# A change to a kernel

A Trainium2 kernel in Tile for eight cores. Each change is traced through the code before it is run; then its result is given, and at the end why.

## The reference

~~~python
import numpy as np
import jax
import jax.numpy as jnp
def _softmax(x, axis=-1):
    return jax.nn.softmax(x, axis=axis)
def _gelu(x):
    return jax.nn.gelu(x, approximate=True)
def _silu(x):
    return jax.nn.silu(x)
def _sigmoid(x):
    return jax.nn.sigmoid(x)
def _layernorm(x, axis=-1, eps=1e-05):
    m = jnp.mean(x, axis=axis, keepdims=True)
    v = jnp.var(x, axis=axis, keepdims=True)
    return (x - m) / jnp.sqrt(v + eps)
def _scatter_add(tgt, idx, src, axis=0):
    return tgt.at[idx].add(src)
def _segment_sum(src, seg, n):
    return jax.ops.segment_sum(src, seg, n)
kernel_name = 'mk_macaron_d1_jaxref_r4_4761e6'
def setup_float32(seed: int=0):
    np.random.seed(seed)
    _w = jnp.asarray
    def _L0_attn_setup():
        import jax, jax.numpy as jnp
        import numpy as np
        H = 256
        B_SZ = 4
        L = 512
        key = jax.random.key(0)
        ks = jax.random.split(key, 7)
        s_in = 1.0 / np.sqrt(H)
        x = jax.random.normal(ks[0], (B_SZ, L, H), dtype=jnp.float32)
        W_proj = jax.random.uniform(ks[1], (4 * H, H), minval=-s_in, maxval=s_in, dtype=jnp.float32)
        W_delta = jax.random.uniform(ks[2], (H, H), minval=-s_in, maxval=s_in, dtype=jnp.float32)
        b_delta = jax.random.uniform(ks[3], (H,), minval=-s_in, maxval=s_in, dtype=jnp.float32)
        A = 0.02 * jax.random.normal(ks[4], (1, 1, H), dtype=jnp.float32)
        Bp = 0.02 * jax.random.normal(ks[5], (1, H, 1), dtype=jnp.float32)
        D = jnp.ones((1,), dtype=jnp.float32)
        return {'x': x, 'W_proj': W_proj, 'A': A, 'Bp': Bp, 'D': D, 'W_delta': W_delta, 'b_delta': b_delta}
    _L0_attn_in = _L0_attn_setup()
    def _L0_ffn_setup():
        import math
        import jax, jax.numpy as jnp
        import numpy as np
        CAPACITY_FACTOR = 1.25
        key = jax.random.key(0)
        ks = jax.random.split(key, 5)
        B, S, H, F, E = (4, 1024, 256, 256, 32)
        scale_in = 1.0 / math.sqrt(H)
        scale_mid = 1.0 / math.sqrt(F)
        return {'x': jax.random.normal(ks[0], (B, S, H), dtype=jnp.float32), 'w_router': jax.random.normal(ks[1], (H, E), dtype=jnp.float32) * scale_in, 'w_gate': jax.random.normal(ks[2], (E, H, F), dtype=jnp.float32) * scale_in, 'w_up': jax.random.normal(ks[3], (E, H, F), dtype=jnp.float32) * scale_in, 'w_down': jax.random.normal(ks[4], (E, F, H), dtype=jnp.float32) * scale_mid}
    _L0_ffn_in = _L0_ffn_setup()
    _d = {'L0_attn_x': _L0_attn_in['x'], 'L0_attn_W_proj': _L0_attn_in['W_proj'], 'L0_attn_A': _L0_attn_in['A'], 'L0_attn_Bp': _L0_attn_in['Bp'], 'L0_attn_D': _L0_attn_in['D'], 'L0_attn_W_delta': _L0_attn_in['W_delta'], 'L0_attn_b_delta': _L0_attn_in['b_delta'], 'L0_ffn_w_router': _L0_ffn_in['w_router'], 'L0_ffn_w_gate': _L0_ffn_in['w_gate'], 'L0_ffn_w_up': _L0_ffn_in['w_up'], 'L0_ffn_w_down': _L0_ffn_in['w_down']}
    _x0 = _d['L0_attn_x']
    _d['L0_attn_x'] = jax.random.normal(jax.random.fold_in(jax.random.key(0), 1), (8, 2048, 256), dtype=_x0.dtype)
    del _x0
    return _d
def reference_float32(L0_attn_x, L0_attn_W_proj, L0_attn_A, L0_attn_Bp, L0_attn_D, L0_attn_W_delta, L0_attn_b_delta, L0_ffn_w_router, L0_ffn_w_gate, L0_ffn_w_up, L0_ffn_w_down):
    def _L0_attn_ref(x, W_proj, A, Bp, D, W_delta, b_delta):
        import jax, jax.numpy as jnp
        import numpy as np
        H = 256
        B_SZ = 4
        L = 512
        h = x.shape[-1]
        proj = x @ W_proj.T
        delta, Bs, Cs, residual = jnp.split(proj, 4, axis=-1)
        delta = jax.nn.softplus(delta @ W_delta.T + b_delta)
        A1 = A[0, 0]
        B1 = Bp[0, :, 0]
        dA = jnp.exp(delta * A1) * B1
        dB = jnp.cumsum(delta * B1, axis=1)
        uC = jnp.sum(x * Cs, axis=1, keepdims=True)
        Csum = jnp.sum(Cs, axis=1, keepdims=True)
        y = dA * uC + dB * Csum
        return y + residual * D
    def _L0_ffn_ref(x, w_router, w_gate, w_up, w_down):
        import math
        import jax, jax.numpy as jnp
        import numpy as np
        CAPACITY_FACTOR = 1.25
        B, S, H = x.shape
        E = w_gate.shape[0]
        T = B * S
        C = int(math.ceil(CAPACITY_FACTOR * T / E))
        xt = x.reshape(T, H)
        logits = xt @ w_router
        probs = jax.nn.softmax(logits, axis=-1)
        top1 = jnp.argmax(probs, axis=-1)
        gate = jnp.take_along_axis(probs, top1[:, None], axis=1)[:, 0]
        onehot = jax.nn.one_hot(top1, E, dtype=jnp.int32)
        pos = jnp.cumsum(onehot, axis=0)[jnp.arange(T), top1] - 1
        accepted = pos < C
        slot = jnp.where(accepted, top1 * C + pos, E * C)
        buf = jnp.zeros((E * C + 1, H), dtype=x.dtype).at[slot].set(xt)
        buf = buf[:E * C].reshape(E, C, H)
        g = jnp.einsum('ech,ehf->ecf', buf, w_gate)
        u = jnp.einsum('ech,ehf->ecf', buf, w_up)
        y = jnp.einsum('ecf,efh->ech', jax.nn.silu(g) * u, w_down)
        out_tok = y.reshape(E * C, H)[jnp.clip(slot, 0, E * C - 1)]
        out_tok = jnp.where(accepted[:, None], out_tok * gate[:, None], 0.0)
        return (xt + out_tok).reshape(B, S, H)
    x = L0_attn_x
    x = x + 0.5 * _L0_ffn_ref(_layernorm(x, axis=-1), L0_ffn_w_router, L0_ffn_w_gate, L0_ffn_w_up, L0_ffn_w_down)
    x = x + _L0_attn_ref(_layernorm(x, axis=-1), L0_attn_W_proj, L0_attn_A, L0_attn_Bp, L0_attn_D, L0_attn_W_delta, L0_attn_b_delta)
    x = x + 0.5 * _L0_ffn_ref(_layernorm(x, axis=-1), L0_ffn_w_router, L0_ffn_w_gate, L0_ffn_w_up, L0_ffn_w_down)
    return x
_drawn_inputs = setup_float32
def setup_float32(seed=0):
    import zlib
    import numpy as np
    out = dict(_drawn_inputs(seed))
    spreads = {}
    factors = {}
    for name, (base, spread) in spreads.items():
        noise = np.random.default_rng([zlib.crc32(name.encode()), seed]).standard_normal(out[name].shape)
        drawn = base * np.exp(spread * noise) if base else spread * noise
        out[name] = jnp.asarray(drawn.astype(out[name].dtype))
    for name, factor in factors.items():
        out[name] = (out[name] * factor).astype(out[name].dtype)
    return out
def setup_inputs():
    return {k: jnp.asarray(v).astype(jnp.bfloat16) for k, v in setup_float32(0).items()}
def reference(**inputs):
    out = reference_float32(**{k: v.astype(jnp.float32) for k, v in inputs.items()})
    return jax.tree.map(lambda v: v.astype(jnp.bfloat16), out)
~~~

## The kernel

This version passes the check below.

~~~python
import contextlib
import numpy as np
from concourse import mybir, bass
from concourse.libnrt import (
    PhysicalAddress,
    get_dma_mask_from_physical,
    logical_to_physical_core_id,
)
dt = mybir.dt
AF = mybir.ActivationFunctionType
ALU = mybir.AluOpType
AX = mybir.AxisListType
P, H, E, NT, L = 128, 256, 32, 16, 2048
NG, GT = 4, 4
CAP = 640
OV = 15
NB = 48
EPS = 1e-5
F32, BF, I32 = dt.float32, dt.bfloat16, dt.int32
ET = mybir.EngineType
def input_shard_spec():
    return {"L0_attn_x": (("core_a", "core_b", "hbm"), None, None)}
class K:
    pass
LNEXP = "natural_log_exp_and_others"
def load_consts(k):
    nc, cp = k.nc, k.cp
    ident = np.eye(P, dtype=np.float32)
    tri = np.triu(np.ones((P, P), np.float32), 1)
    rev = np.tile((E - np.arange(E)).astype(np.float32), (P, 1))
    pidx = np.arange(P, dtype=np.float32)[:, None]
    oio = np.tile(np.arange(OV, dtype=np.float32), (P, 1))
    eio = np.tile(np.arange(E, dtype=np.float32), (P, 1))
    packed = np.concatenate([ident, tri, rev, pidx, oio, eio], 1)
    c = nc.inline_tensor(np.ascontiguousarray(packed), "kconst")
    ct = cp.tile([P, packed.shape[1]], F32, name="ct")
    nc.scalar.dma_start(out=ct[:], in_=c[:, :])
    k.identf = ct[:, 0:P]
    k.rev = ct[:, 2 * P : 2 * P + E]
    k.pidx = ct[:, 2 * P + E : 2 * P + E + 1]
    q = 2 * P + E + 1
    k.oio = ct[:, q : q + OV]
    k.eio = ct[:, q + OV : q + OV + E]
    k.ident = cp.tile([P, P], BF, name="ident")
    nc.vector.tensor_copy(k.ident[:], ct[:, 0:P])
    k.tri = cp.tile([P, P], BF, name="tri")
    nc.vector.tensor_copy(k.tri[:], ct[:, P : 2 * P])
    k.ones = cp.tile([P, 512], BF, name="ones")
    nc.vector.memset(k.ones[:], 1.0)
    k.zero = cp.tile([P, GT * E], BF, name="zero")
    nc.vector.memset(k.zero[:], 0.0)
    k.nhalf = cp.tile([P, GT], F32, name="nhalf")
    nc.vector.memset(k.nhalf[:], -0.5)
    k.eps = cp.tile([P, 1], F32, name="eps")
    nc.vector.memset(k.eps[:], EPS)
    before = np.zeros((8, P, 8), np.float32)
    for r in range(8):
        before[r, :, :r] = 1.0
    btab = nc.inline_tensor(before, "kbefore")
    k.before = cp.tile([P, 8], F32, name="before")
    pid = nc.sync.partition_id()
    nc.sync.dma_start(
        out=k.before[:],
        in_=btab[bass.ds(pid, 1), :, :].rearrange("a p r -> (a p) r"),
    )
    wr = cp.tile([P, 2, E], BF, name="wr")
    nc.scalar.dma_start(
        out=wr[:], in_=k.ins["L0_ffn_w_router"].rearrange("(k p) e -> p k e", p=P)
    )
    k.wr = wr
def sp_dma(k, out, in_):
    d = k.nc.sync.dma_start(out=out, in_=in_)
    if k.sp_last is not None:
        after(k, d, k.sp_last)
    k.sp_last = d
def load_expert_weights(k, q):
    for e0 in (4 * q, 4 * q + 2):
        es = slice(e0, e0 + 2)
        for kk in range(2):
            rows = slice(kk * P, (kk + 1) * P)
            for s, name in ((2 * kk, "L0_ffn_w_gate"), (2 * kk + 1, "L0_ffn_w_up"), (4 + kk, "L0_ffn_w_down")):
                sp_dma(k, k.W[:, es, s, :], k.ins[name][es, rows, :].rearrange("e p f -> p e f"))
def load_blocks(k, f, q):
    xrows = f.xbuf[:, :].rearrange("(e r) h -> r e h", r=L)
    if q == 0:
        f.xbs = [k.sp.tile([P, 16, H], BF, name=n) for n in ("xlT", "dl")]
    sp_dma(k, f.xbs[q // 4][:, 4 * (q % 4) : 4 * (q % 4) + 4, :], xrows[0:P, 4 * q : 4 * q + 4, :])
def after(k, inst, prev):
    k.tc.add_manual_dep(
        inst.ins,
        prev.ins.name,
        mybir.DependencyInfo(mybir.DependencyClass.NoSync, mybir.DependencyReason.DATA),
        reason="phase order",
    )
def layernorm_group(k, src, g, dst, f=None):
    nc, sp = k.nc, k.sp
    st = sp.tile([P, GT, 6], F32, name="ln_st")
    mv = sp.tile([P, GT, 2], F32, name="ln_mv")
    for j in range(GT):
        nc.vector.bn_stats(st[:, j, :], src[:, g * GT + j, :])
        nc.vector.bn_aggr(mv[:, j, :], st[:, j, :])
    rstd = sp.tile([P, GT], F32, name="ln_rstd")
    ve = sp.tile([P, GT], F32, name="ln_ve")
    if f is None:
        nc.vector.tensor_scalar(ve[:], mv[:, :, 1], EPS, None, ALU.add)
        k.pows.append(nc.gpsimd.tensor_tensor(rstd[:], ve[:], k.nhalf[:], ALU.pow))
    else:
        ln = nc.scalar.activation(ve[:], mv[:, :, 1], AF.Ln, bias=k.eps[:])
        if k.behind is not None:
            after(k, ln, k.behind)
        nc.scalar.activation(rstd[:], ve[:], AF.Exp, scale=-0.5)
    nb = sp.tile([P, GT], F32, name="ln_nb")
    nc.vector.scalar_tensor_tensor(nb[:], mv[:, :, 0], -1.0, rstd[:], ALU.mult, ALU.mult)
    for j in range(GT):
        if j:
            nc.scalar.activation(
                dst[:, g * GT + j, 0:H],
                src[:, g * GT + j, :],
                AF.Identity,
                bias=nb[:, j : j + 1],
                scale=rstd[:, j : j + 1],
            )
        else:
            nc.vector.tensor_scalar(
                dst[:, g * GT + j, 0:H],
                src[:, g * GT + j, :],
                rstd[:, j : j + 1],
                nb[:, j : j + 1],
                ALU.mult,
                ALU.add,
            )
    if f is not None:
        ts = slice(g * GT, (g + 1) * GT)
        nc.vector.tensor_scalar(f.hs[:, ts], rstd[:], 0.5, 1.0, ALU.mult, ALU.add)
        nc.vector.tensor_scalar(f.hb[:, ts], nb[:], 0.5, None, ALU.mult)
def transpose_group(k, src, g, dst):
    nc = k.nc
    tp = k.pp.tile([P, 2, GT, P], BF, name="pA")
    for kk in range(2):
        for j in range(GT):
            nc.tensor.transpose(tp[:, kk, j, :], src[:, g * GT + j, kk * P : (kk + 1) * P], k.ident[:])
    nc.scalar.copy(dst, tp[:].rearrange("p k j t -> p k (j t)"))
def ffn_front_group(k, f, g):
    nc, sp = k.nc, k.sp
    layernorm_group(k, f.src, g, f.xn, f)
    xnT = sp.tile([P, 2, GT * P], BF, name="xnT")
    transpose_group(k, f.xn, g, xnT[:])
    lg = k.pp.tile([P, GT, E], F32, name="pB")
    for j in range(GT):
        for kk in range(2):
            nc.tensor.matmul(
                lg[:, j, :], lhsT=xnT[:, kk, j * P : (j + 1) * P], rhs=k.wr[:, kk, :], start=kk == 0, stop=kk == 1
            )
    ts = slice(g * GT, (g + 1) * GT)
    mx = sp.tile([P, GT], F32, name="mx")
    nc.vector.tensor_reduce(mx[:], lg[:], AX.X, ALU.max)
    nc.vector.tensor_tensor(f.ds[:, ts, :], lg[:], mx[:].unsqueeze(2).to_broadcast([P, GT, E]), ALU.subtract)
    sc = sp.tile([P, GT, E], F32, name="sc")
    revb = k.rev.unsqueeze(1).to_broadcast([P, GT, E])
    nc.vector.scalar_tensor_tensor(sc[:], f.ds[:, ts, :], 0.0, revb, ALU.is_equal, ALU.mult)
    nc.vector.tensor_reduce(f.fi[:, ts], sc[:], AX.X, ALU.max)
    nc.vector.tensor_tensor(
        f.oh[:, ts, :], revb, f.fi[:, ts].unsqueeze(2).to_broadcast([P, GT, E]), ALU.is_equal
    )
    rk = k.pp.tile([P, GT, E], F32, name="pC")
    oh = f.oh
    t0 = g * GT
    nc.tensor.matmul(
        rk[:].rearrange("p j e -> p (j e)"),
        lhsT=k.ident[:],
        rhs=k.zero[:],
        start=True,
        stop=False,
    )
    for t in range(t0):
        nc.tensor.matmul(
            rk[:],
            lhsT=k.ones[:, 0:P],
            rhs=oh[:, t, :].unsqueeze(1).to_broadcast([P, GT, E]),
            start=False,
            stop=False,
            skip_group_check=True,
        )
    for j in range(1, GT):
        for jj in range(j):
            nc.tensor.matmul(
                rk[:, j, :],
                lhsT=k.ones[:, 0:P],
                rhs=oh[:, t0 + jj, :],
                start=False,
                stop=False,
                skip_group_check=True,
            )
    nc.tensor.matmul(
        rk[:].rearrange("p j e -> p (j e)"),
        lhsT=k.tri[:],
        rhs=oh[:, ts, :].rearrange("p j e -> p (j e)"),
        start=False,
        stop=True,
    )
    rs = sp.tile([P, GT, E], F32, name="rs")
    nc.vector.tensor_tensor(rs[:], rk[:], oh[:, ts, :], ALU.mult)
    nc.vector.tensor_reduce(f.rank[:, ts], rs[:], AX.X, ALU.add)
    row = sp.tile([P, GT], F32, name="row")
    nc.vector.scalar_tensor_tensor(row[:], f.fi[:, ts], -float(L), f.rank[:, ts], ALU.mult, ALU.add)
    nc.vector.tensor_scalar(f.ri[:, ts], row[:], float(E * L), None, ALU.add)
    for j in range(GT):
        sc_i = nc.gpsimd.indirect_dma_start(
            out=f.xbuf[:, :],
            out_offset=bass.IndirectOffsetOnAxis(ap=f.ri[:, t0 + j : t0 + j + 1], axis=0),
            in_=f.xn[:, t0 + j, :],
            in_offset=None,
        )
        key = f"scatter{f.i}"
        k.tc.declare_no_dep(sc_i.ins, group=key, reason="each token has a row of its own")
        k.tc.add_to_no_dep_group(key, sc_i.ins)
def ffn_probs(k, f):
    nc, sp = k.nc, k.sp
    ex = sp.tile([P, NT, E], F32, name="sel")
    nc.scalar.activation(ex[:], f.ds[:], AF.Exp)
    se = sp.tile([P, NT], F32, name="se")
    nc.vector.tensor_reduce(se[:], ex[:], AX.X, ALU.add)
    f.gt = sp.tile([P, NT], F32, name="gt")
    nc.vector.reciprocal(f.gt[:], se[:])
def ffn_counts(k, f):
    nc, sp = k.nc, k.sp
    cnt = sp.tile([P, E], F32, name="cnt")
    cps = k.pp.tile([P, E], F32, name="pB")
    for t in range(NT):
        nc.tensor.matmul(cps[:], lhsT=k.ones[:, 0:P], rhs=f.oh[:, t, :], start=t == 0, stop=t == NT - 1)
    nc.vector.tensor_copy(cnt[:], cps[:])
    f.cnt = cnt
    every = sp.tile([P, 8, E], F32, name="every")
    with k.tc.collective(replica_groups=[list(range(8))], shared_outs=[every[:]], sems=1) as cc:
        inc = cc.remote_dma_broadcast_einops(every[:], cnt[:], remote_sem=cc.sems[0], repeat="R p e -> S p R e")
        cc.wait_inc(cc.sems[0], inc, acquire=[every[:]])
    f.every = every
def ffn_accept(k, f):
    nc, sp = k.nc, k.sp
    prv = sp.tile([P, 8, E], F32, name="prv")
    nc.vector.tensor_tensor(prv[:], f.every[:], k.before[:].unsqueeze(2).to_broadcast([P, 8, E]), ALU.mult)
    prior = sp.tile([P, E], F32, name="prior")
    nc.vector.tensor_reduce(prior[:], prv[:].rearrange("p r e -> p e r"), AX.X, ALU.add)
    room = sp.tile([P, E], F32, name="room")
    nc.vector.tensor_scalar(room[:], prior[:], -1.0, float(CAP), ALU.mult, ALU.add)
    f.na = sp.tile([P, E], F32, name=f"na{f.i}")
    nc.vector.scalar_tensor_tensor(f.na[:], room[:], 0.0, f.cnt[:], ALU.max, ALU.min)
def ffn_map(k, f, na):
    nc, sp = k.nc, k.sp
    c1 = sp.tile([P, E], I32, name="c1")
    nc.vector.tensor_scalar(c1[:], na[:], 127.0, None, ALU.add)
    c2 = sp.tile([P, E], I32, name="c2")
    nc.vector.tensor_scalar(c2[:], c1[:], 7, None, ALU.arith_shift_right)
    nb = sp.tile([P, E], F32, name="nb")
    nc.vector.tensor_scalar(nb[:], c2[:], -float(f.skip), 0.0, ALU.add, ALU.max)
    cum = sp.tile([P, E], F32, name="cum")
    nc.vector.tensor_tensor_scan(cum[:], k.ones[:, 0:E], nb[:], 0.0, ALU.mult, ALU.add)
    bb = sp.tile([P, E], F32, name=f"bb{f.i}")
    nc.vector.tensor_tensor(bb[:], cum[:], nb[:], ALU.subtract)
    f.tot = sp.tile([P, 1], I32, name=f"tot{f.i}")
    nc.vector.tensor_copy(f.tot[:], cum[:, E - 1 : E])
    def col(name):
        return sp.tile([P, 1], F32, name=name)
    done, eo, bo, no = sp.tile([P, E], F32, name="done"), col("eo"), col("bo"), col("no")
    nc.vector.scalar_tensor_tensor(done[:], cum[:], k.pidx, k.ones[:, 0:E], ALU.is_le, ALU.mult, accum_out=eo[:])
    dm = sp.tile([P, E], F32, name="dm")
    nc.vector.scalar_tensor_tensor(dm[:], done[:], 1.0, nb[:], ALU.mult, ALU.mult, accum_out=bo[:])
    dn = sp.tile([P, E], F32, name="dn")
    nc.vector.scalar_tensor_tensor(dn[:], k.eio, eo[:], na[:], ALU.is_equal, ALU.mult, accum_out=no[:])
    jo = col("jo")
    nc.vector.tensor_scalar(jo[:], k.pidx, bo[:], float(f.skip), ALU.subtract, ALU.add)
    vals = sp.tile([P, 3], F32, name="vals")
    nc.vector.scalar_tensor_tensor(vals[:, 0:1], eo[:], float(E), eo[:], ALU.is_lt, ALU.mult)
    nc.vector.scalar_tensor_tensor(vals[:, 1:2], eo[:], float(E), jo[:], ALU.is_lt, ALU.mult)
    lm = col("lm")
    nc.vector.scalar_tensor_tensor(lm[:], vals[:, 1:2], -float(P), no[:], ALU.mult, ALU.add)
    lm2 = col("lm2")
    nc.vector.tensor_scalar(lm2[:], lm[:], -1.0, 0.0, ALU.add, ALU.max)
    nc.vector.tensor_scalar(vals[:, 2:3], lm2[:], 127.0, None, ALU.min)
    dgv = sp.tile([P, 3, NB], BF, name="dgv")
    nc.vector.tensor_tensor(
        dgv[:],
        k.ident[:, 0:NB].unsqueeze(1).to_broadcast([P, 3, NB]),
        vals[:].unsqueeze(2).to_broadcast([P, 3, NB]),
        ALU.mult,
    )
    mp = k.pp.tile([P, 3, NB], F32, name="pB")
    nc.tensor.matmul(
        mp[:].rearrange("p a o -> p (a o)"),
        lhsT=k.ones[:, 0:P],
        rhs=dgv[:].rearrange("p a o -> p (a o)"),
        start=True,
        stop=True,
    )
    f.oe = sp.tile([P, NB], I32, name=f"oe{f.i}")
    nc.vector.tensor_copy(f.oe[:], mp[:, 0, :])
    i1 = sp.tile([P, NB], F32, name="i1")
    nc.vector.tensor_scalar(i1[:], mp[:, 2, :], k.pidx, None, ALU.min)
    i2 = sp.tile([P, NB], F32, name="i2")
    nc.vector.scalar_tensor_tensor(i2[:], mp[:, 1, :], float(P), i1[:], ALU.mult, ALU.add)
    f.orow = sp.tile([P, NB], I32, name=f"orow{f.i}")
    nc.vector.scalar_tensor_tensor(f.orow[:], mp[:, 0, :], float(L), i2[:], ALU.mult, ALU.add)
    f.bb = bb
def ffn_slots(k, f):
    nc, sp = k.nc, k.sp
    ohf = f.oh
    def pick(v, name):
        sel = sp.tile([P, NT, E], F32, name="sel")
        nc.vector.tensor_tensor(sel[:], ohf[:], v[:].unsqueeze(1).to_broadcast([P, NT, E]), ALU.mult)
        o = sp.tile([P, NT], F32, name=name)
        nc.vector.tensor_reduce(o[:], sel[:], AX.X, ALU.add)
        return o
    nt = pick(f.na, "nt")
    ob = pick(f.bb, "ob")
    acc = sp.tile([P, NT], F32, name="acc")
    nc.vector.tensor_tensor(acc[:], f.rank[:], nt[:], ALU.is_lt)
    b = sp.tile([P, NT], F32, name="sb")
    nc.vector.tensor_scalar(b[:], ob[:], float(P), float(P * (E - 1) * f.skip), ALU.mult, ALU.add)
    if f.skip:
        first = sp.tile([P, NT], F32, name="first")
        nc.vector.tensor_scalar(first[:], f.rank[:], float(P), None, ALU.is_lt)
        a = sp.tile([P, NT], F32, name="sa")
        nc.vector.tensor_scalar(a[:], f.fi[:], -float(P), float(P * E), ALU.mult, ALU.add)
        d = sp.tile([P, NT], F32, name="sd")
        nc.vector.tensor_tensor(d[:], a[:], b[:], ALU.subtract)
        nc.vector.tensor_tensor(d[:], d[:], first[:], ALU.mult)
        nc.vector.tensor_tensor(b[:], d[:], b[:], ALU.add)
    nc.vector.tensor_tensor(b[:], b[:], f.rank[:], ALU.add)
    f.slot = sp.tile([P, NT], I32, name=f"slot{f.i}")
    nc.vector.tensor_tensor(f.slot[:], b[:], acc[:], ALU.mult)
    gt = f.gt
    f.gate = sp.tile([P, NT], F32, name=f"gate{f.i}")
    nc.vector.scalar_tensor_tensor(f.gate[:], acc[:], 0.5, gt[:], ALU.mult, ALU.mult)
def ffn_experts(k, f):
    nc, sp, W = k.nc, k.sp, k.W
    yrows = f.ybuf[:, :].rearrange("(b p) h -> p b h", p=P)
    yos = [sp.tile([P, 16, H], BF, name=n) for n in ("cs", "xl")]
    for q in range(8):
        xb = f.xbs[q // 4][:, 4 * (q % 4) : 4 * (q % 4) + 4, :]
        yo = yos[q // 4][:, 4 * (q % 4) : 4 * (q % 4) + 4, :]
        for hf in range(2):
            e0 = 4 * q + 2 * hf
            tp = k.pp.tile([P, 2, 2, P], BF, name="pA")
            for b in range(2):
                for kk in range(2):
                    nc.tensor.transpose(tp[:, kk, b, :], xb[:, 2 * hf + b, kk * P : (kk + 1) * P], k.ident[:])
            xT = sp.tile([P, 2, 2, P], BF, name="xT")
            nc.vector.tensor_copy(xT[:], tp[:])
            gp = k.pp.tile([P, 2, 2, P], F32, name="pB")
            up = k.pp.tile([P, 2, 2, P], F32, name="pC")
            for dst, s in ((gp, 0), (up, 1)):
                for b in range(2):
                    for j in range(2):
                        for kk in range(2):
                            nc.tensor.matmul(
                                dst[:, b, j, :],
                                lhsT=W[:, e0 + b, 2 * kk + s, j * P : (j + 1) * P],
                                rhs=xT[:, kk, b, :],
                                start=kk == 0,
                                stop=kk == 1,
                            )
            si = sp.tile([P, 2, 2, P], BF, name="si")
            nc.scalar.activation(si[:], gp[:], AF.Silu)
            hT = sp.tile([P, 2, 2, P], BF, name="hT")
            nc.vector.tensor_tensor(hT[:], up[:], si[:], ALU.mult)
            yp = k.pp.tile([P, 2, H], F32, name="pD")
            for b in range(2):
                for j in range(2):
                    nc.tensor.matmul(
                        yp[:, b, :], lhsT=hT[:, b, j, :], rhs=W[:, e0 + b, 4 + j, :], start=j == 0, stop=j == 1
                    )
            ev = nc.scalar.copy(yo[:, 2 * hf : 2 * hf + 2, :], yp[:])
        nc.sync.dma_start(out=yrows[:, 4 * q : 4 * q + 4, :], in_=yo)
        if q % 2 == 1:
            ts = slice(q // 2 * GT, (q // 2 + 1) * GT)
            for t in range(ts.start, ts.stop):
                bs = nc.gpsimd.tensor_scalar(
                    f.base[:, t, :], f.src[:, t, :], f.hs[:, t : t + 1], f.hb[:, t : t + 1], ALU.mult, ALU.add
                )
                k.tc.add_manual_dep(
                    bs.ins,
                    ev.ins.name,
                    mybir.DependencyInfo(mybir.DependencyClass.NoSync, mybir.DependencyReason.DATA),
                    reason="phase order",
                )
def ffn_blocks(k, f, few, more):
    n = k.nc.values_load(f.tot[0:1, 0:1], min_val=0, max_val=E + OV)
    with k.tc.If(n > few) as cmp:
        blocks_unit(k, f, range(0, more))
        with k.tc.If(n > more):
            blocks_unit(k, f, range(more, OV if f.skip else E + OV))
    if few:
        with cmp.Else():
            blocks_unit(k, f, range(0, few))
def blocks_unit(k, f, todo):
    nc, sp, W = k.nc, k.sp, k.W
    ev, xb, xT, hh = {}, {}, {}, {}
    def head(o):
        ev[o] = nc.tensor.value_load(f.oe[0:1, o : o + 1], min_val=0, max_val=E - 1)
        xb[o] = k.yg.tile([P, H], BF, name="yg")
        nc.gpsimd.indirect_dma_start(
            out=xb[o][:],
            out_offset=None,
            in_=f.xbuf[:, :],
            in_offset=bass.IndirectOffsetOnAxis(ap=f.orow[:, o : o + 1], axis=0),
        )
    def first(o):
        tp = k.pp.tile([P, 2, P], BF, name="pA")
        for kk in range(2):
            nc.tensor.transpose(tp[:, kk, :], xb[o][:, kk * P : (kk + 1) * P], k.ident[:])
        xT[o] = sp.tile([P, 2, P], BF, name="xT")
        nc.vector.tensor_copy(xT[o][:], tp[:])
    def second(o):
        gu = k.pp.tile([P, 2, H], F32, name="pB")
        for kk in range(2):
            nc.tensor.matmul(
                gu[:],
                lhsT=xT[o][:, kk, :],
                rhs=W[:, bass.ds(ev[o], 1), 2 * kk : 2 * kk + 2, :].rearrange("p a c f -> p (a c) f"),
                start=kk == 0,
                stop=kk == 1,
            )
        si = sp.tile([P, H], BF, name="si")
        nc.scalar.activation(si[:], gu[:, 0, :], AF.Silu)
        hh[o] = sp.tile([P, H], BF, name="hho")
        nc.vector.tensor_tensor(hh[o][:], gu[:, 1, :], si[:], ALU.mult)
    def third(o):
        tp2 = k.pp.tile([P, 2, P], BF, name="pC")
        for kk in range(2):
            nc.tensor.transpose(tp2[:, kk, :], hh[o][:, kk * P : (kk + 1) * P], k.ident[:])
        hT = sp.tile([P, 2, P], BF, name="hT")
        nc.scalar.copy(hT[:], tp2[:])
        yp = k.pp.tile([P, H], F32, name="pD")
        for j in range(2):
            nc.tensor.matmul(
                yp[:],
                lhsT=hT[:, j, :],
                rhs=W[:, bass.ds(ev[o], 1), 4 + j, :].rearrange("p a f -> p (a f)"),
                start=j == 0,
                stop=j == 1,
            )
        yo = k.yo4.tile([P, H], BF, name="yo4")
        nc.vector.tensor_copy(yo[:], yp[:])
        row = (E * f.skip + o) * P
        (nc.gpsimd if f.skip else nc.sync).dma_start(out=f.ybuf[row : row + P, :], in_=yo[:])
    todo = list(todo)
    m, ahead = len(todo), 6
    for o in todo[:ahead]:
        head(o)
    for i in range(m + 2):
        if i < m:
            first(todo[i])
        if 0 <= i - 1 < m:
            second(todo[i - 1])
        if 0 <= i - 2 < m:
            third(todo[i - 2])
        if i + ahead < m:
            head(todo[i + ahead])
def ffn_gather_group(k, f, g):
    f.yg = getattr(f, "yg", {})
    for t in range(g * GT, (g + 1) * GT):
        f.yg[t] = k.yg.tile([P, H], BF, name="yg")
        ld = k.nc.gpsimd.indirect_dma_start(
            out=f.yg[t][:],
            out_offset=None,
            in_=f.ybuf[:, :],
            in_offset=bass.IndirectOffsetOnAxis(ap=f.slot[:, t : t + 1], axis=0),
        )
        if f.skip and g > 1:
            after(k, ld, k.pows[g - 2])
def ffn_combine_group(k, f, g, dst, make_base):
    nc = k.nc
    for t in range(g * GT, (g + 1) * GT):
        if make_base:
            bs = nc.scalar.activation(
                f.base[:, t, :], f.src[:, t, :], AF.Identity, bias=f.hb[:, t : t + 1], scale=f.hs[:, t : t + 1]
            )
        nc.vector.scalar_tensor_tensor(
            dst(t), f.yg[t][:], f.gate[:, t : t + 1], f.base[:, t, :], ALU.mult, ALU.add
        )
def attn_weights(k):
    nc, sp, cp, ins = k.nc, k.sp, k.cp, k.ins
    wp = ins["L0_attn_W_proj"]
    wall = sp.tile([P, 6, H], BF, name="cs")
    for i, r0 in enumerate((0, 512, 768)):
        nc.scalar.dma_start(
            out=wall[:, 2 * i : 2 * i + 2, :], in_=wp[r0 : r0 + H, :].rearrange("(c p) h -> p c h", p=P)
        )
    wd = sp.tile([P, 2, H], BF, name="dl")
    nc.scalar.dma_start(out=wd[:], in_=ins["L0_attn_W_delta"].rearrange("(c p) h -> p c h", p=P))
    vecs = sp.tile([P, 3, 2], BF, name="vecs")
    with nc.allow_non_contiguous_dma(reason="256-element vectors"):
        nc.scalar.dma_start(out=vecs[:, 0, :], in_=ins["L0_attn_A"].rearrange("a b (c p) -> p (a b c)", p=P))
        nc.scalar.dma_start(out=vecs[:, 1, :], in_=ins["L0_attn_Bp"].rearrange("a (c p) b -> p (a b c)", p=P))
        nc.scalar.dma_start(out=vecs[:, 2, :], in_=ins["L0_attn_b_delta"].rearrange("(c p) -> p c", p=P))
        dv = sp.tile([P, 1], BF, name="dv")
        nc.scalar.dma_start(out=dv[:], in_=ins["L0_attn_D"][:].unsqueeze(0).to_broadcast([P, 1]))
    k.vec = cp.tile([P, 3, 2], F32, name="vec")
    nc.vector.tensor_copy(k.vec[:], vecs[:])
    dvf = sp.tile([P, 1], F32, name="dvf")
    nc.vector.tensor_copy(dvf[:], dv[:])
    def tr(src):
        tp = k.pp.tile([P, 2, H], BF, name="pA")
        for c in range(2):
            for kk in range(2):
                nc.tensor.transpose(tp[:, kk, c * P : (c + 1) * P], src[:, c, kk * P : (kk + 1) * P], k.ident[:])
        return tp
    tp = tr(wd)
    wdT = sp.tile([P, 2, H], BF, name="xlT")
    nc.vector.tensor_copy(wdT[:], tp[:])
    tp = tr(wall[:, 2:4, :])
    k.wcT = cp.tile([P, 2, H], BF, name="wcT")
    nc.vector.tensor_copy(k.wcT[:], tp[:])
    k.wc = cp.tile([P, 2, H], BF, name="wc")
    nc.vector.tensor_copy(k.wc[:], wall[:, 2:4, :])
    tp = tr(wall[:, 4:6, :])
    k.wrT = cp.tile([P, 2, H], BF, name="wrT")
    nc.vector.tensor_scalar(k.wrT[:], tp[:], dvf[:], None, ALU.mult)
    wf = k.pp.tile([P, 2, H], F32, name="pB")
    for kk in range(2):
        for m in range(2):
            nc.tensor.matmul(
                wf[:, kk, :], lhsT=wall[:, m, kk * P : (kk + 1) * P], rhs=wdT[:, m, :], start=m == 0, stop=m == 1
            )
    k.wfT = cp.tile([P, 2, H], BF, name="wfT")
    nc.vector.tensor_copy(k.wfT[:], wf[:])
def attn_front_group(k, a, g):
    nc, sp = k.nc, k.sp
    layernorm_group(k, k.res, g, a.xl)
    transpose_group(k, a.xl, g, a.xlT[:, :, g * 512 : (g + 1) * 512])
    for c in range(2):
        for j in range(GT):
            t = g * GT + j
            nc.tensor.matmul(
                a.G[c][:, 0 : H + 1],
                lhsT=a.xl[:, t, c * P : (c + 1) * P],
                rhs=a.xl[:, t, 0 : H + 1],
                start=t == 0,
                stop=t == NT - 1,
            )
    for c in range(2):
        z = k.pp.tile([P, 512], F32, name="pB")
        for kk in range(2):
            nc.tensor.matmul(
                z[:],
                lhsT=k.wfT[:, kk, c * P : (c + 1) * P],
                rhs=a.xlT[:, kk, g * 512 : (g + 1) * 512],
                start=kk == 0,
                stop=kk == 1,
            )
        part = sp.tile([P, 1], F32, name="dsum")
        a.softplus = nc.scalar.activation(
            a.dl[:, c, g * 512 : (g + 1) * 512],
            z[:],
            AF.Softplus,
            bias=k.vec[:, 2, c : c + 1],
            accum_out=part[:],
        )
        nc.vector.tensor_tensor_scan(
            a.cs[:, c, g * 512 : (g + 1) * 512],
            k.ones[:, 0:512],
            a.dl[:, c, g * 512 : (g + 1) * 512],
            0.0 if g == 0 else a.last[c],
            ALU.mult,
            ALU.add,
        )
        if g == 0:
            a.last[c] = part[:]
        else:
            tot = sp.tile([P, 1], F32, name="dtot")
            nc.vector.tensor_tensor(tot[:], a.last[c], part[:], ALU.add)
            a.last[c] = tot[:]
def attn_middle(k, a):
    nc, sp = k.nc, k.sp
    a.ex = sp.tile([P, 2, L], BF, name="x")
    pre = nc.scalar.preload_act_table_set(LNEXP)
    after(k, pre, a.softplus)
    for hf in range(2):
        for c in range(2):
            k.behind = nc.scalar.activation(
                a.ex[:, c, hf * 1024 : (hf + 1) * 1024],
                a.dl[:, c, hf * 1024 : (hf + 1) * 1024],
                AF.Exp,
                scale=k.vec[:, 0, c : c + 1],
            )
            after(k, k.behind, pre)
    s = sp.tile([P, 2], F32, name="ssum")
    uc = sp.tile([P, 2], F32, name="uc")
    junk = sp.tile([P, H], F32, name="prv")
    for c in range(2):
        nc.vector.tensor_copy(s[:, c : c + 1], a.G[c][:, H : H + 1])
    for c in range(2):
        nc.vector.scalar_tensor_tensor(
            junk[:], a.G[c][:, 0:H], 1.0, k.wc[:, c, :], ALU.mult, ALU.mult, accum_out=uc[:, c : c + 1]
        )
    sh = sp.tile([P, 2, 2], BF, name="sh")
    nc.vector.tensor_copy(sh[:, 0, :], s[:])
    nc.vector.tensor_tensor(sh[:, 1, :], s[:], sh[:, 0, :], ALU.subtract)
    cp_ = k.pp.tile([P, 2], F32, name="pD")
    for c in range(2):
        for kk in range(2):
            for w in range(2):
                nc.tensor.matmul(
                    cp_[:, c : c + 1],
                    lhsT=k.wcT[:, kk, c * P : (c + 1) * P],
                    rhs=sh[:, w, kk : kk + 1],
                    start=kk == 0 and w == 0,
                    stop=kk == 1 and w == 1,
                )
    sc = sp.tile([P, 2, 2], F32, name="scal")
    nc.vector.tensor_tensor(sc[:, 0, :], uc[:], k.vec[:, 1, :], ALU.mult)
    nc.vector.tensor_tensor(sc[:, 1, :], cp_[:], k.vec[:, 1, :], ALU.mult)
    a.dg = sp.tile([P, 2, 2, P], BF, name="dg")
    for w in range(2):
        for c in range(2):
            nc.vector.tensor_scalar(a.dg[:, w, c, :], k.identf, sc[:, w, c : c + 1], None, ALU.mult)
def attn_out_tile(k, a, t):
    nc = k.nc
    o = k.pp.tile([P, H], F32, name="pD")
    cols = slice(t * P, (t + 1) * P)
    nc.tensor.matmul(o[:], lhsT=a.xlT[:, 0, cols], rhs=k.wrT[:, 0, :], start=True, stop=False)
    for c in range(2):
        hc = slice(c * P, (c + 1) * P)
        for w, src in enumerate((a.ex, a.cs)):
            nc.tensor.matmul(
                o[:, hc], lhsT=src[:, c, cols], rhs=a.dg[:, w, c, :], start=False, stop=False, skip_group_check=True
            )
    nc.tensor.matmul(
        o[:], lhsT=a.xlT[:, 1, cols], rhs=k.wrT[:, 1, :], start=False, stop=True
    )
    nc.vector.tensor_tensor(k.res[:, t, :], o[:], k.res[:, t, :], ALU.add)
def send_group(k, cc, g, ot, gath):
    tc = k.tc
    for arm in tc.SwitchCoreId([ET.Pool], n=256):
        me = arm.logical % 8
        first = arm.logical - me
        phys = [logical_to_physical_core_id(first + r, arm.node_id_4, trn_type="TRN2") for r in range(8)]
        masks = [get_dma_mask_from_physical(phys[r], phys[0]) for r in range(8)]
        if me == 0:
            if g == 0:
                cc.wait_entry_barrier(synchronizes=k.shared)
            cc.wait_inc(cc.sems[g], sum(popcount(m) for m in masks[1:]), acquire=[gath[:, :, :]])
        else:
            pa = PhysicalAddress.from_phys(phys[0])
            cc.remote_dma(
                out_ap=gath[me - 1].rearrange("(t p) h -> p t h", p=P),
                in_ap=ot[:, g * GT : (g + 1) * GT, :],
                remote_sem=cc.sems[g],
                pid=pa.pnc,
                routing_id=pa.rid,
                dma_engine_mask=masks[me],
            )
def popcount(m):
    return bin(m).count("1")
def make_ffn(k, i, skip, src, base):
    f = K()
    nc, sp = k.nc, k.sp
    f.i, f.skip, f.src, f.base = i, skip, src, base
    f.xn = sp.tile([P, NT, H], BF, name="xn")
    f.ds = sp.tile([P, NT, E], F32, name="ds")
    f.oh = sp.tile([P, NT, E], BF, name="oh")
    f.fi = sp.tile([P, NT], F32, name="fi")
    f.rank = sp.tile([P, NT], F32, name="rank")
    f.ri = sp.tile([P, NT], I32, name=f"ri{i}")
    f.hs = sp.tile([P, NT], F32, name="hs")
    f.hb = sp.tile([P, NT], F32, name="hb")
    f.xbuf, f.ybuf = k.xbuf, k.ybuf
    return f
def kernel(tc, ins, outs):
    nc = tc.nc
    k = K()
    k.nc, k.tc, k.ins = nc, tc, ins
    out = outs[0]
    with (
        tc.sbuf_pool(name="const", bufs=1) as cp,
        tc.sbuf_pool(name="work", bufs=1) as sp1,
        tc.sbuf_pool(name="rot", bufs=2) as sp2,
        tc.sbuf_pool(name="gathered", bufs=8) as yg,
        tc.sbuf_pool(name="results", bufs=4) as yo4,
        tc.tile_pool(name="psum", bufs=2, space=bass.MemoryType.PSUM) as pp,
    ):
        class SP:
            rot = {
                "xb", "yo", "xT", "si", "hT", "xbo", "xTo", "sio", "hho", "hTo", "yoo", "yg",
                "ln_st", "ln_nb", "ln_hs", "ln_hb", "ln_mv", "ln_ve", "ln_rstd", "mx", "sc", "rs", "row", "ri",
            }
            seen = 0
            def tile(self, shape, dtype, name):
                if name in ("dsum", "dtot"):
                    SP.seen += 1
                    name = f"{name}{SP.seen}"
                return (sp2 if name in self.rot else sp1).tile(shape, dtype, name=name)
        k.cp, k.sp, k.pp, k.yg, k.yo4 = cp, SP(), pp, yg, yo4
        k.sp_last = None
        x = sp1.tile([P, NT, H], BF, name="x")
        xsrc = ins["L0_attn_x"][0].rearrange("(t p) h -> p t h", p=P)
        for g in range(NG):
            sp_dma(k, x[:, g * GT : (g + 1) * GT, :], xsrc[:, g * GT : (g + 1) * GT, :])
        k.xbuf = nc.dram_tensor("xbuf", [E * L, H], BF)
        k.ybuf = nc.dram_tensor("ybuf", [(E + OV) * P, H], BF)
        nc.scalar.preload_act_table_set(LNEXP)
        load_consts(k)
        zt = sp1.tile([P, 8, H], BF, name="xl")
        nc.vector.memset(zt[:], 0.0)
        for q in range(4):
            sp_dma(k, k.xbuf[:, :].rearrange("(e r) h -> r e h", r=L)[0:P, 8 * q : 8 * q + 8, :], zt[:])
        k.W = cp.tile([P, E, 6, H], BF, name="W")
        k.res = sp1.tile([P, NT, H], F32, name="res")
        k.behind = None
        k.pows = []
        f1 = make_ffn(k, 1, 1, x, k.res)
        for g in range(NG):
            ffn_front_group(k, f1, g)
        attn_weights(k)
        for q in range(5):
            load_expert_weights(k, q)
        for q in range(4):
            load_blocks(k, f1, q)
        for q in range(5, 8):
            load_expert_weights(k, q)
            if q < 7:
                load_blocks(k, f1, 2 * q - 6)
                load_blocks(k, f1, 2 * q - 5)
        ffn_counts(k, f1)
        ffn_map(k, f1, f1.cnt)
        ffn_blocks(k, f1, 0, 4)
        ffn_probs(k, f1)
        ffn_experts(k, f1)
        ffn_accept(k, f1)
        ffn_slots(k, f1)
        a = K()
        a.xl = sp1.tile([P, NT, H + 2], BF, name="xl")
        nc.vector.memset(a.xl[:, :, H : H + 2], 1.0)
        a.xlT = sp1.tile([P, 2, L], BF, name="xlT")
        a.dl = sp1.tile([P, 2, L], BF, name="dl")
        a.cs = sp1.tile([P, 2, L], BF, name="cs")
        a.last = [None, None]
        a.G = [k.pp.tile([P, 512], F32, name="pC") for _ in range(2)]
        for g in range(NG):
            if g == 0:
                ffn_gather_group(k, f1, 0)
            if g + 1 < NG:
                ffn_gather_group(k, f1, g + 1)
            ffn_combine_group(k, f1, g, lambda t: k.res[:, t, :], False)
            attn_front_group(k, a, g)
        attn_middle(k, a)
        f3 = make_ffn(k, 3, 0, k.res, k.res)
        for g in range(NG):
            for j in range(GT):
                attn_out_tile(k, a, g * GT + j)
            ffn_front_group(k, f3, g)
        ffn_counts(k, f3)
        ffn_probs(k, f3)
        ffn_accept(k, f3)
        ffn_map(k, f3, f3.na)
        ffn_blocks(k, f3, 8, 16)
        ffn_slots(k, f3)
        ot = sp1.tile([P, NT, H], BF, name="xl")
        gath = [nc.dram_tensor(f"gath{g}", [7, GT * P, H], BF) for g in range(NG)]
        k.shared = [t[:, :, :] for t in gath]
        pid = nc.sync.partition_id()
        with tc.collective(replica_groups=[list(range(8))], shared_outs=[t[:, :, :] for t in gath], sems=NG) as cc:
            ffn_gather_group(k, f3, 0)
            for g in range(NG):
                if g + 1 < NG:
                    ffn_gather_group(k, f3, g + 1)
                ffn_combine_group(k, f3, g, lambda t: ot[:, t, :], True)
                send_group(k, cc, g, ot, gath[g])
                rows = slice(g * GT * P, (g + 1) * GT * P)
                with tc.If(pid == 0):
                    nc.sync.dma_start(
                        out=out[0, rows, :].rearrange("(t p) h -> p t h", p=P), in_=ot[:, g * GT : (g + 1) * GT, :]
                    )
                    nc.sync.dma_start(out=out[1:8, rows, :], in_=gath[g][:, :, :])
~~~

## The check

Each version is built for the chip and then run in the instruction-level simulator with its race detector on. The run must end, and the outputs must be finite and agree with the reference within bounds. A version can fail by a data race, a semaphore race, a deadlock, NaN or inf, wrong values, a read of memory that it has not written, or a refusal by the build. The simulator fills memory that was never written with NaN and refuses most reads of bytes that still belong to an earlier tile. Tile gives a tile its slot at its first write; tiles of one tag take their slots in the order in which the code first writes them, while other ready work may be reordered; a deadlock over slots is found when the kernel is built.

## Change 1, to the kernel above

~~~diff
--- before.py
+++ after.py
@@ -217,7 +217,7 @@
 def ffn_probs(k, f):
     nc, sp = k.nc, k.sp
     ex = sp.tile([P, NT, E], F32, name="sel")
-    nc.scalar.activation(ex[:], f.ds[:], AF.Exp)
+    f.ex_last = nc.scalar.activation(ex[:], f.ds[:], AF.Exp)
     se = sp.tile([P, NT], F32, name="se")
     nc.vector.tensor_reduce(se[:], ex[:], AX.X, ALU.add)
     f.gt = sp.tile([P, NT], F32, name="gt")
@@ -301,6 +301,9 @@
     f.orow = sp.tile([P, NB], I32, name=f"orow{f.i}")
     nc.vector.scalar_tensor_tensor(f.orow[:], mp[:, 0, :], float(L), i2[:], ALU.mult, ALU.add)
     f.bb = bb
+def ffn_slot_tiles(k, f):
+    f.slot = k.sp.tile([P, NT], I32, name=f"slot{f.i}")
+    f.gate = k.sp.tile([P, NT], F32, name=f"gate{f.i}")
 def ffn_slots(k, f):
     nc, sp = k.nc, k.sp
     ohf = f.oh
@@ -326,10 +329,8 @@
         nc.vector.tensor_tensor(d[:], d[:], first[:], ALU.mult)
         nc.vector.tensor_tensor(b[:], d[:], b[:], ALU.add)
     nc.vector.tensor_tensor(b[:], b[:], f.rank[:], ALU.add)
-    f.slot = sp.tile([P, NT], I32, name=f"slot{f.i}")
     nc.vector.tensor_tensor(f.slot[:], b[:], acc[:], ALU.mult)
     gt = f.gt
-    f.gate = sp.tile([P, NT], F32, name=f"gate{f.i}")
     nc.vector.scalar_tensor_tensor(f.gate[:], acc[:], 0.5, gt[:], ALU.mult, ALU.mult)
 def ffn_experts(k, f):
     nc, sp, W = k.nc, k.sp, k.W
@@ -383,16 +384,16 @@
                     mybir.DependencyInfo(mybir.DependencyClass.NoSync, mybir.DependencyReason.DATA),
                     reason="phase order",
                 )
-def ffn_blocks(k, f, few, more):
+def ffn_blocks(k, f, few, more, also=None):
     n = k.nc.values_load(f.tot[0:1, 0:1], min_val=0, max_val=E + OV)
     with k.tc.If(n > few) as cmp:
-        blocks_unit(k, f, range(0, more))
+        blocks_unit(k, f, range(0, more), also)
         with k.tc.If(n > more):
             blocks_unit(k, f, range(more, OV if f.skip else E + OV))
     if few:
         with cmp.Else():
-            blocks_unit(k, f, range(0, few))
-def blocks_unit(k, f, todo):
+            blocks_unit(k, f, range(0, few), also)
+def blocks_unit(k, f, todo, also=None):
     nc, sp, W = k.nc, k.sp, k.W
     ev, xb, xT, hh = {}, {}, {}, {}
     def head(o):
@@ -456,6 +457,8 @@
             third(todo[i - 2])
         if i + ahead < m:
             head(todo[i + ahead])
+        if i == 2 and also is not None:
+            also()
 def ffn_gather_group(k, f, g):
     f.yg = getattr(f, "yg", {})
     for t in range(g * GT, (g + 1) * GT):
@@ -475,6 +478,7 @@
             bs = nc.scalar.activation(
                 f.base[:, t, :], f.src[:, t, :], AF.Identity, bias=f.hb[:, t : t + 1], scale=f.hs[:, t : t + 1]
             )
+            after(k, bs, f.ex_last)
         nc.vector.scalar_tensor_tensor(
             dst(t), f.yg[t][:], f.gate[:, t : t + 1], f.base[:, t, :], ALU.mult, ALU.add
         )
@@ -556,32 +560,34 @@
             bias=k.vec[:, 2, c : c + 1],
             accum_out=part[:],
         )
-        nc.vector.tensor_tensor_scan(
-            a.cs[:, c, g * 512 : (g + 1) * 512],
-            k.ones[:, 0:512],
-            a.dl[:, c, g * 512 : (g + 1) * 512],
-            0.0 if g == 0 else a.last[c],
-            ALU.mult,
-            ALU.add,
-        )
+        if g + 1 < NG:
+            attn_scan(k, a, g, c)
+        else:
+            a.end[c] = a.last[c]
         if g == 0:
             a.last[c] = part[:]
         else:
             tot = sp.tile([P, 1], F32, name="dtot")
             nc.vector.tensor_tensor(tot[:], a.last[c], part[:], ALU.add)
             a.last[c] = tot[:]
+def attn_scan(k, a, g, c):
+    k.nc.vector.tensor_tensor_scan(
+        a.cs[:, c, g * 512 : (g + 1) * 512],
+        k.ones[:, 0:512],
+        a.dl[:, c, g * 512 : (g + 1) * 512],
+        0.0 if g == 0 else (a.last if g + 1 < NG else a.end)[c],
+        ALU.mult,
+        ALU.add,
+    )
 def attn_middle(k, a):
     nc, sp = k.nc, k.sp
     a.ex = sp.tile([P, 2, L], BF, name="x")
     pre = nc.scalar.preload_act_table_set(LNEXP)
     after(k, pre, a.softplus)
-    for hf in range(2):
+    for lo, hi in ((0, 512), (512, 1024), (1024, L)):
         for c in range(2):
             k.behind = nc.scalar.activation(
-                a.ex[:, c, hf * 1024 : (hf + 1) * 1024],
-                a.dl[:, c, hf * 1024 : (hf + 1) * 1024],
-                AF.Exp,
-                scale=k.vec[:, 0, c : c + 1],
+                a.ex[:, c, lo:hi], a.dl[:, c, lo:hi], AF.Exp, scale=k.vec[:, 0, c : c + 1]
             )
             after(k, k.behind, pre)
     s = sp.tile([P, 2], F32, name="ssum")
@@ -614,6 +620,8 @@
     for w in range(2):
         for c in range(2):
             nc.vector.tensor_scalar(a.dg[:, w, c, :], k.identf, sc[:, w, c : c + 1], None, ALU.mult)
+    for c in range(2):
+        attn_scan(k, a, NG - 1, c)
 def attn_out_tile(k, a, t):
     nc = k.nc
     o = k.pp.tile([P, H], F32, name="pD")
@@ -639,13 +647,14 @@
         if me == 0:
             if g == 0:
                 cc.wait_entry_barrier(synchronizes=k.shared)
-            cc.wait_inc(cc.sems[g], sum(popcount(m) for m in masks[1:]), acquire=[gath[:, :, :]])
+            for r in range(1, 8):
+                cc.wait_inc(cc.sems[7 * g + r - 1], popcount(masks[r]), acquire=[gath[r - 1][:, :]])
         else:
             pa = PhysicalAddress.from_phys(phys[0])
             cc.remote_dma(
-                out_ap=gath[me - 1].rearrange("(t p) h -> p t h", p=P),
+                out_ap=gath[me - 1][:, :].rearrange("(t p) h -> p t h", p=P),
                 in_ap=ot[:, g * GT : (g + 1) * GT, :],
-                remote_sem=cc.sems[g],
+                remote_sem=cc.sems[7 * g + me - 1],
                 pid=pa.pnc,
                 routing_id=pa.rid,
                 dma_engine_mask=masks[me],
@@ -676,7 +685,7 @@
         tc.sbuf_pool(name="work", bufs=1) as sp1,
         tc.sbuf_pool(name="rot", bufs=2) as sp2,
         tc.sbuf_pool(name="gathered", bufs=8) as yg,
-        tc.sbuf_pool(name="results", bufs=4) as yo4,
+        tc.sbuf_pool(name="results", bufs=8) as yo4,
         tc.tile_pool(name="psum", bufs=2, space=bass.MemoryType.PSUM) as pp,
     ):
         class SP:
@@ -727,6 +736,7 @@
         ffn_probs(k, f1)
         ffn_experts(k, f1)
         ffn_accept(k, f1)
+        ffn_slot_tiles(k, f1)
         ffn_slots(k, f1)
         a = K()
         a.xl = sp1.tile([P, NT, H + 2], BF, name="xl")
@@ -734,7 +744,7 @@
         a.xlT = sp1.tile([P, 2, L], BF, name="xlT")
         a.dl = sp1.tile([P, 2, L], BF, name="dl")
         a.cs = sp1.tile([P, 2, L], BF, name="cs")
-        a.last = [None, None]
+        a.last, a.end = [None, None], [None, None]
         a.G = [k.pp.tile([P, 512], F32, name="pC") for _ in range(2)]
         for g in range(NG):
             if g == 0:
@@ -753,13 +763,13 @@
         ffn_probs(k, f3)
         ffn_accept(k, f3)
         ffn_map(k, f3, f3.na)
-        ffn_blocks(k, f3, 8, 16)
-        ffn_slots(k, f3)
+        ffn_slot_tiles(k, f3)
+        ffn_blocks(k, f3, 8, 16, lambda: ffn_slots(k, f3))
         ot = sp1.tile([P, NT, H], BF, name="xl")
-        gath = [nc.dram_tensor(f"gath{g}", [7, GT * P, H], BF) for g in range(NG)]
-        k.shared = [t[:, :, :] for t in gath]
-        pid = nc.sync.partition_id()
-        with tc.collective(replica_groups=[list(range(8))], shared_outs=[t[:, :, :] for t in gath], sems=NG) as cc:
+        gath = [[nc.dram_tensor(f"gath{g}_{r}", [GT * P, H], BF) for r in range(1, 8)] for g in range(NG)]
+        k.shared = [t[:, :] for row in gath for t in row]
+        pid = nc.partition_id()
+        with tc.collective(replica_groups=[list(range(8))], shared_outs=k.shared, sems=7 * NG) as cc:
             ffn_gather_group(k, f3, 0)
             for g in range(NG):
                 if g + 1 < NG:
@@ -771,4 +781,5 @@
                     nc.sync.dma_start(
                         out=out[0, rows, :].rearrange("(t p) h -> p t h", p=P), in_=ot[:, g * GT : (g + 1) * GT, :]
                     )
-                    nc.sync.dma_start(out=out[1:8, rows, :], in_=gath[g][:, :, :])
+                    for r in range(1, 8):
+                        (nc.sync if r < 4 else nc.scalar).dma_start(out=out[r, rows, :], in_=gath[g][r - 1][:, :])
~~~

### Trace

1. Hunks in order.
 - `ffn_probs`: keeps the Exp as `f.ex_last`; buffers unchanged.
 - `ffn_slot_tiles`: creates `slot{i}` and `gate{i}` ([128,16], 64 B per partition); `ffn_slots` now only writes them.
 - `ffn_blocks` and `blocks_unit`: new `also`, called at `i == 2`.
 - `ffn_combine_group`: `after(k, bs, f.ex_last)`.
 - `attn_front_group`, `attn_scan`, `attn_middle`: the scan of group 3 moves to the end of `attn_middle`; `a.end` holds its seed; the Exps are cut 512/512/1024.
 - `send_group`: 28 semaphores instead of 4, one DRAM tensor per sender and group.
 - Pool `results`: 4 to 8 slots.
 - Kernel: `ffn_slot_tiles` calls, `a.end`, `ffn_slots` of f3 inside the blocks, `pid = nc.partition_id()`, seven output copies over two queues.

2. Is the seed of the moved scan right? At g=0 the scan takes 0.0, then `a.last[c] = part[:]`. At g=1 it takes part0, then `a.last` becomes part0+part1; at g=2 it takes that, then `a.last` becomes the sum of parts 0 to 2. At g=3 the `else` runs `a.end[c] = a.last[c]` before the update, so `a.end[c]` is the sum of parts 0 to 2, the value the old scan took. `attn_scan(k, a, 3, c)` picks `a.end`, since 3+1 < 4 is false. The seed tile is `dtot` with a unique number, so no later tile shares its slot. The seed closes.

3. Are columns 1536 to 2047 of `a.cs` written before use? `attn_middle` traces both scans before any `attn_out_tile`, and the first reader of those columns is t=12. The same tile is named in both, so the read after write is tracked. `a.dl` stays live, and no later tile has the tag `dl` or `cs`. The scan operands are SBUF on Vector as before, with no PSUM use.

4. Do the cut Exps cover `a.ex`? The ranges [0,512), [512,1024) and [1024,2048), for two c, cover 2 x 2048 once. `k.behind` is the last one traced, the 1024-wide c=1, as before the c=1 second half. Each has its edge from `pre`. The f3 `Ln` still follows the last Exp. Coverage complete.

5. `after(k, bs, f.ex_last)`: `make_base` is True only for f3, and `ffn_probs(k, f3)` has set the attribute. Both instructions are on Scalar, and the Exp needs only `f.ds`, nothing from the combine, so no cycle. The Trainium skill's PSUM page says ScalarE's queue is strict FIFO, so an ordering edge on one engine costs no wait.

6. Where does `also` run? For f1, `few` is 0 and `also` is None. For f3 the call is `ffn_blocks(k, f3, 8, 16, ...)`. The If arm has m=16, loop i=0..17, and fires at i=2 once. The inner If gets `range(16, 47)` without `also`. The Else arm has m=8, loop 0..9, and fires at i=2 once. So on n=5 the Else writes `slot3` and `gate3`; on n=12 the outer arm does; on n=20 the outer arm does, before the inner one. Every path writes them exactly once.

7. Do the inputs exist there? `f.oh`, `f.rank` come from the front groups, `f.na` from `ffn_accept`, `f.bb` from `ffn_map`, `f.gt` from `ffn_probs`; all are traced before `ffn_blocks`. With `skip` 0, the `first` branch is absent and `b` is ob x 128 + rank. Values equal the former ones.

8. Can slots or arms lock up? `slot3` and `gate3` are created before the If, and each name has one tile in a one-slot pool. The first write is in the If arm, the second in the Else arm, on the same Vector queue, and the gathers after both read that same tile. `sel` (one slot) is written by `ffn_probs`, then twice per arm: in an arm, ob's product follows nt's `tensor_reduce`, all on Vector and in code order. `nt`, `ob`, `acc` and `sb` are rewritten in the Else after their last read in the If arm. None of their readers lies beyond the arm. The If unit needs `f.gt`, so the Exp and reduce of `ffn_probs` precede it. No wait points backward.

9. Do the inserted Vector operations disturb their neighbours? At i=2 of the If arm they stand after `third(0)` and `head(8)`. They read SBUF only, use no PSUM tag and no `xT`, `si` or `yg` slot. The next `first(3)` copy waits on its own `pA` tile. The order is harmless.

10. Space. The results pool grows by 4 x 512 B = 2,048 B. Total: const about 105,800 (W 98,304), work about 81,250 (`res` 16,384, `xl` 8,256, `x`, `xn`, `cs`, `dl`, `xlT` 8,192 each), rotating about 9,800, `yg` 4,096, results 4,096: about 205,000. The SBUF page of the Trainium skill gives about 208 KiB usable, 212,992. About 7.9 KB remain, above the 5 KiB band.

11. Semaphores. Sender me=1, g=0 uses `cc.sems[0]`; me=7, g=0 uses 6; me=4, g=2 uses 17; me=7, g=3 uses 27. The receiver waits `cc.sems[7 * g + r - 1]`, the same numbers, each for `popcount(masks[r])`, the same addend of the old sum. The sender passes `masks[me]`. Each semaphore has one incrementing DMA and one wait, so no different increments can meet it. 28 plus Tile's 27 plus one for each counts collective stays below the 256 on the core, of which some are reserved; whether the builder caps `sems` is not printed.

12. Does each receiver read have its acquire? `wait_inc` for r acquires `gath[r - 1][:, :]`, and the copy of r reads that same tensor, so Tile has a write to order it after. `wait_entry_barrier(synchronizes=k.shared)` runs at g=0 over all 28, and `shared_outs=k.shared` lists the same APs. Shapes: a [512,256] destination viewed `(t p) h -> p t h` is [128,4,256], equal to `ot[:, 4g:4g+4, :]`; the output copy is [512,256] to `out[r, rows, :]`, r=1..7. Rows of core 0 keep their own copy. Nothing is written twice.

13. `pid`. Inside `tc.If(pid == 0)` Scalar now issues DMAs, so the condition must exist on more than Sync. `nc.partition_id()` replaces the Sync-only value, in the way `nc.values_load` serves the other multi-engine Ifs. The Trainium skill's DMA page lists ACT as an HWDGE issuer for plain copies, so r=4..7 are legal there. Pool's waits are outside that If, hence no crossing of arms.

14. Weighing. No printed line leaves a byte unwritten, a semaphore shared or a cycle. The riskiest new access is the gather of `f.slot` after the If, whose tile is first written inside an arm; it is closed by both arms calling `also` at `i == 2` on a tile made before the If. A residual doubt is the builder's handling of that first write and of 28 semaphores. The forecast is that the version passes.

Verdict before the run: it passes the check (chance of passing: 82 in 100).

### Result

The version passed the check.

## Why change 1 passed

A near version gave wrong values:

~~~text
AssertionError: relative error 1.553515e-01 > 2e-2
assert 0.15535145958431645 < 0.02
~~~

From that version to this one:

~~~diff
--- before.py
+++ after.py
@@ -564,5 +564,5 @@
             attn_scan(k, a, g, c)
         else:
-            a.end = list(a.last)
+            a.end[c] = a.last[c]
         if g == 0:
             a.last[c] = part[:]
@@ -745,5 +745,5 @@
         a.dl = sp1.tile([P, 2, L], BF, name="dl")
         a.cs = sp1.tile([P, 2, L], BF, name="cs")
-        a.last = [None, None]
+        a.last, a.end = [None, None], [None, None]
         a.G = [k.pp.tile([P, 512], F32, name="pC") for _ in range(2)]
         for g in range(NG):
~~~

The easiest break is the carry of the moved scan. `attn_scan(k, a, NG - 1, c)` is traced in `attn_middle`, after the front loop has finished, so it cannot read `a.last[c]`: at g=3 that entry has already become the sum of parts 0 to 3. It needs the sum of parts 0 to 2, saved per half by `a.end[c] = a.last[c]` before that half's update.

The near version saved with `a.end = list(a.last)` inside the loop over c. At c=0 the copy is right for both halves. Then `a.last[0]` becomes the sum of parts 0 to 3, and at c=1 the whole list is copied again, so `a.end[0]` takes that total. `a.end[1]` stays right. The scan for c=0 over columns 1536 to 2047 then starts one group too high, adding part 3 to every `cs` value there, and `attn_out_tile` multiplies these through `a.dg`. The values stay finite: the run reports `relative error 1.553515e-01 > 2e-2`.

The message gives only the error. The cause is pinned by the differing lines, since the second one merely creates the two-entry list that item assignment needs. The deciding rule is plain Python evaluation order in the code.

The trace in hindsight. Step 2 decided it: it places `a.end[c] = a.last[c]` before the update and gets parts 0 to 2 for each half.

Step 13 is false in "Pool's waits are outside that If" as to `cc.wait_inc`: by default it executes nothing and itself holds no engine; core 0's later accesses to the `acquire=` buffers wait for the count.

Step 13 also guessed that `nc.partition_id()` works as `nc.values_load` does, and step 11 left open a cap on `sems`. The pass settles both for the build and simulator, as it does step 14's doubt about a first write inside an arm. The chip was not run.

To carry over. When a step that reads running per-index state is moved out of its loop, trace what the saved copy holds after the last index: a whole-list copy taken inside the inner loop also picks up entries already advanced.
